# A change to a kernel

A Trainium2 kernel in raw Bass. Each change is traced through the code before it is run; then its result is given, and at the end why.

## The inputs

The reference program's inputs, by name, type and shape:

~~~text
x: float32 [4, 512, 512]
itok_BxS_13_99985: int32 [4, 512]
ctx_2048: float32 [4, 512, 512]
L0_ffn_norm_w: float32 [512]
L0_ffn_gate_w: float32 [32, 512]
L0_ffn_w13: float32 [32, 512, 512]
L0_ffn_w2: float32 [32, 256, 512]
L0_ffn_shared_gate_w: float32 [512, 256]
L0_ffn_shared_up_w: float32 [512, 256]
L0_ffn_shared_down_w: float32 [256, 512]
~~~

## The kernel

This version passes the check below. Parts that the changes do not touch are left out, as marked.

~~~python
from contextlib import ExitStack
import concourse.bass as bass
from concourse import mybir
F32 = mybir.dt.float32
F32R = mybir.dt.float32r
BF16 = mybir.dt.bfloat16
I32 = mybir.dt.int32
U32 = mybir.dt.uint32
ALU = mybir.AluOpType
ACT = mybir.ActivationFunctionType
AX = mybir.AxisListType
P = 128
D = 512
C = D // P
TOKENS = 2048
G = TOKENS // P
E1 = 4
VOCAB = 25000
PER_EXPERT = VOCAB // E1
E2 = 32
K = 4
INNER = 256
CI = INNER // P
CAP = 2 * TOKENS * K // E2
MAX1 = 20
MAX2 = 96
MIN_PAIRS = 8
BACK1 = 7
BACK2 = 3
BACK_ADD = 8
RING = 4
MIN_QUADS = MIN_PAIRS // 2
TILE_BASE = P
STEP_PAIRS1 = MAX1 // 2 + 1
STEP_PAIRS = MAX2 // 2 + 1
STEP_ADDS = (MAX2 + BACK_ADD) // 2 + 1
PAD = P
LN_EPS = 1e-5
RMS_EPS = 1e-6
W_SETS = 3
HL = C + CI
GROUPS = G // RING - 1
WARM = 24
class Memory:
    pass
class Tile:
    def __init__(self, pair, off):
        self.off = off
        self.n = 2 * pair + off
        self.half = pair + off // 2
        self.par = off % 2
class Slot:
    def __init__(self, quad, off, rel):
        self.rel = rel
        self.n = RING * quad + off
        self.par = off % 2
        self.ring = off % RING
        self.turn = quad + off // RING
def wait(eng, sem, value):
    if isinstance(value, int) and value <= 0:
        return
    eng.wait_ge(sem, value)
# ... lines 63 to 86 left out
    def body(quad):
        for u in range(RING // 2):
            look(2 * quad + u)
            for b in range(2):
                for part, s in skews:
                    t = Slot(quad, 2 * u + b - s, b - s)
                    if not isinstance(t.n, int) or t.n >= 0:
                        emit(part, t)
# ... lines 95 to 103 left out
class Chain:
    def __init__(self, eng, sem):
        self.eng, self.sem, self.n = eng, sem, 0
    def __call__(self, ins):
        self.n += 1
        ins.then_inc(self.sem, 1)
        self.eng.wait_ge(self.sem, self.n)
def tensors(nc, m, top):
    sb = m.sb
    m.ident = sb("ident", [P, P], F32, top)
    m.before = sb("before", [P, P], F32, top)
    m.ones = sb("ones", [P, P], F32, top)
    m.ones_b = sb("ones_b", [P, P], BF16, top)
    m.before_b = sb("before_b", [P, P], BF16, top)
    m.iota_row = sb("iota_row", [P, P], F32, top)
    m.part_id = sb("part_id", [P, 1], F32, top)
    m.pad_row = sb("pad_row", [P, 1], F32, top)
    m.minus_half = sb("minus_half", [P, 2], F32, top)
    m.tokcol = sb("tokcol", [P, G], F32, top)
    m.normw = sb("normw", [P, D], F32, top)
    m.ghl = sb("ghl", [P, C, 2 * E2], F32R, top)
    m.gather1 = sb("gather1", [P, MAX1], I32, top)
    m.scatter1 = sb("scatter1", [P, MAX1], I32, top)
    m.tab1 = sb("tab1", [1, 2, STEP_PAIRS1], I32, top)
    m.gather2 = sb("gather2", [P, MAX2 + RING], I32, top)
    m.scatter2 = sb("scatter2", [P, MAX2], I32, top)
    m.weight2 = sb("weight2", [P, MAX2], F32, top)
    m.tab2 = sb("tab2", [1, 4, STEP_ADDS], I32, top)
    m.topw = sb("topw", [P, G, K], F32, top)
    m.last_part = sb("last_part", [P, P], F32, top)
    m.sidx1 = sb("sidx1", [P, 4], I32, top)
    m.spare = sb("spare", [P, 2], F32, top)
    m.wh_s = sb("wh_s", [P, HL, D], F32R, top)
# ... lines 137 to 139 left out
def number_of_pairs(eng, entry, most):
    return eng.value_load(entry, min_val=0, max_val=most // 2 - MIN_PAIRS) + MIN_PAIRS
def number_of_quads(eng, entry):
    return eng.value_load(entry, min_val=0, max_val=MAX2 // RING - MIN_QUADS) + MIN_QUADS
def pack(dve, k, packed, entries, back, base, pairs):
    if len(entries.shape) == 3:
        two = entries.rearrange("p r (q b) -> p r b q", b=2)
        digit = lambda i: two[:, :, i % 2, i // 2:i // 2 + pairs]
    else:
        two = entries.rearrange("p (q b) -> p b q", b=2)
        digit = lambda i: two[:, i % 2, i // 2:i // 2 + pairs]
    k(dve.tensor_copy(packed, digit(back)))
    for i in range(back - 1, -1, -1):
        k(dve.scalar_tensor_tensor(out=packed, in0=packed, scalar=float(base), in1=digit(i), op0=ALU.mult, op1=ALU.add))
def looked_up(eng, row, back, base, found):
    def look(pair):
        v = eng.value_load(row[:, bass.ds(pair, 1)], min_val=0, max_val=base ** (back + 1) - 1)
        for i in range(back + 1):
            found[i - back] = (v // base ** i) % base
    return look
def semaphores(nc, stack, prefix, names):
    return {n: stack.enter_context(nc.semaphore(prefix + n)) for n in names}
def three_products(pe, acc, left_hi, left_lo, right_hi, right_lo, start, stop):
    pe.matmul(acc, left_hi, right_hi, start=start, stop=False)
    pe.matmul(acc, left_hi, right_lo, start=False, stop=False)
    return pe.matmul(acc, left_lo, right_hi, start=False, stop=stop)
def keep_busy(pe, m, acc, times):
    for _ in range(times):
        pe.matmul(acc[:, 0:P], m.ones_b[:], m.before_b[:], start=True, stop=True)
def build(nc, m):
    with ExitStack() as top:
        m.sb = lambda name, shape, dt, stack: stack.enter_context(nc.sbuf_tensor(name, shape, dt))
        tensors(nc, m, top)
        m.s = {n: top.enter_context(nc.semaphore(n)) for n in (
            "consts", "chain0", "chain1", "ctx_hi", "ctx_split", "gate_hi", "gate_split", "counted",
            "onehot", "table", "tid_loaded", "norm_loaded", "gate_loaded", "sh_loaded", "sh_hi", "prefix", "zero_pad",
            "ctx_loaded0", "ctx_loaded1", "ctx_loaded2", "ctx_loaded3", "carried", "sh_lo", "listed", "ranked", "counts",
            "rows0", "rows1", "rows2", "rows3", "stored0", "stored1", "spread", "spread_row", "early")}
        m.carry = lambda eng: eng.sem_inc(m.s["carried"], 1)
        m.top = top
        m.block = top.enter_context(nc.Block())
        with ExitStack() as st:
            m.cth = m.sb("cth", [P, E1, C, D], F32R, st)
            m.ctl = m.sb("ctl", [P, E1, C, D], F32R, st)
            context(nc, m)
        with ExitStack() as st:
            m.wh = m.sb("wh", [P, W_SETS, HL, D], F32R, st)
            m.wl = m.sb("wl", [P, W_SETS, HL, D], F32R, st)
            m.raw = m.sb("raw", [P, 2, HL, D], F32, st)
            shared_routing_and_experts(nc, m)
def context(nc, m):
    with ExitStack() as st:
        def sb(name, shape, dt=F32):
            return m.sb(name, shape, dt, st)
        def ps(name, shape):
            return st.enter_context(nc.psum_tensor(name, shape, F32))
# ... lines 196 to 201 left out
        KEPT = 8
# ... lines 203 to 222 left out
        ps_prefix, ps_table = (ps(n, [P, D]) for n in ("ps_prefix", "ps_table"))
        ps_cnt, ps_rank = ps_prefix[:, 0:E1], ps_prefix[:, E1:E1 + G * E1]
        ps_list = ps_table[:, 0:2 * MAX1]
        ps_spread = ps_prefix[0:1, P:(1 + GROUPS) * P].rearrange("p (q n) -> p q n", q=GROUPS)
        SHARED = 8
        STATIC = 12
        spread = sb("spread", [P, GROUPS])
        furthest = sb("furthest", [1, 3, GROUPS])
        before_last = sb("before_last", [1, 1])
        sraw = sb("sraw", [P, HL, D])
        graw = sb("graw", [P, C, E2])
        zeros = m.both[:, RING * D:]
        slope = sb("slope", [P, 2])
        offset = sb("offset", [P, 2])
        tidi = sb("tidi", [P, G], I32)
        tidf = sb("tidf", [P, G])
        M = sb("M1", [P, G, E1], BF16)
        reach = sb("reach1", [P, E1 + 1, G])
        slots = sb("slots1", [P, G, E1])
        row = sb("row1", [P, 8, E1])
        rowi = sb("row1i", [P, E1], I32)
        sel = sb("sel1", [P, 4, G])
        seli = sb("sel1i", [P, 3, G], I32)
        HOT = P + 2 * MAX1
        hot = xr[:].rearrange("p k n -> p (k n)").bitcast(BF16)[:, 0:G * HOT].rearrange("p (g n) -> p g n", g=G)
        first_of = sb("first_of", [P, G])
        tabf = sb("tab1f", [P, 3, MAX1])
        cmp = sb("cmp1", [1, MAX1 + 1, E1])
        tbf = sb("tb1f", [1, 2, BACK1 + MAX1 + 1])
        block = m.block
        def moving(n):
            return not isinstance(n, int) or n >= STATIC
        def slot(t):
            return t.n if isinstance(t.n, int) and t.n < RING else t.par
        def last(t):
            return t.off >= -2
        def final(t):
            return t.off == -1
        def room(t):
            return t.par if last(t) else 2 + t.par
        def emptied(eng, t):
            if not last(t):
                wait(eng, hbs[room(t)], 16 * t.half)
        def landed(eng, t):
            eng.wait_ge(gx[slot(t)], 16 if isinstance(t.n, int) and t.n < RING else 16 * t.half)
        def in_front(n):
            if not isinstance(n, int) or n > RING - 1:
                return ()
            return {0: (0,), 1: (1, 2, 3), 2: (), 3: ()}[n]
        def piece(n):
            return slice(2 * (n - SHARED), 2 * (n - SHARED) + 2)
        @block.sync
        def _(sp):
# ... lines 276 to 280 left out
            for q in gx:
                sp.wait_ge(q, 16)
            sp.dma_start(m.normw[:], m.norm_w.to_broadcast([P, D])).then_inc(m.s["norm_loaded"], 16)
            sp.dma_start(sraw[:, 0:C, 0:INNER], m.sg.rearrange("(c p) n -> p c n", p=P)).then_inc(m.s["sh_loaded"], 16)
            sp.dma_start(sraw[:, 0:C, INNER:D], m.su.rearrange("(c p) n -> p c n", p=P)).then_inc(m.s["sh_loaded"], 16)
# ... lines 286 to 288 left out
            sp.wait_ge(m.s["zero_pad"], 16)
            sp.wait_ge(m.s["early"], 1)
            tiles = number_of_pairs(sp, m.tab1[0:1, 1, 0:1], MAX1) * 2
            reach, one, both = ([sp.value_load(m.tab1[0:1, 1, 1 + i * GROUPS + q:2 + i * GROUPS + q], min_val=low, max_val=high)
                                 for q in range(GROUPS)] for i, (low, high) in enumerate(((2, MAX1), (0, 1), (0, 1))))
            def stored(sp, q):
                sp.wait_ge(m.s["stored0"], 16 * ((reach[q] + 1) // 2))
                sp.wait_ge(m.s["stored1"], 16 * (reach[q] // 2))
                sp.wait_ge(m.stored_last[0], 16 * one[q] + 16)
                sp.wait_ge(m.stored_last[1], 16 * both[q] + 16)
            m.stored = stored
            sp.wait_ge(s["stat1"], tiles)
            sp.wait_ge(s["xr"], tiles)
            sp.wait_ge(s["h"], tiles)
            m.carry(sp)
            m.stored(sp, 0)
            for i in range(RING):
                sp.dma_start(m.tokens[:, i], m.hb_dram[i * P:(i + 1) * P, 0:D]).then_inc(m.s[f"rows{i}"], 16)
        @block.gpsimd
        def _(pool):
            k = Chain(pool, m.s["chain0"])
            k(nc.gpsimd.memset(m.ones[:], 1.0))
            nc.gpsimd.memset(m.ones_b[:], 1.0)
            nc.gpsimd.affine_select(out=m.ident[:], in_=m.ones[:], compare_op=ALU.is_equal, fill=0.0, base=0,
                                    pattern=[[-1, P]], channel_multiplier=1)
            k(nc.gpsimd.affine_select(out=m.before[:], in_=m.ones[:], compare_op=ALU.is_gt, fill=0.0, base=0,
                                      pattern=[[1, P]], channel_multiplier=-1))
            nc.gpsimd.tensor_copy(m.before_b[:], m.before[:])
            nc.gpsimd.iota(m.iota_row[:], pattern=[[1, P]], base=0, channel_multiplier=0,
                           allow_small_or_imprecise_dtypes=True)
            nc.gpsimd.iota(m.tokcol[:], pattern=[[P, G]], base=1, channel_multiplier=1,
                           allow_small_or_imprecise_dtypes=True)
            nc.gpsimd.iota(first_of[:], pattern=[[P, G]], base=0, channel_multiplier=0,
                           allow_small_or_imprecise_dtypes=True)
            nc.gpsimd.iota(m.pad_row[:], pattern=[[0, 1]], base=TOKENS + 1, channel_multiplier=1,
                           allow_small_or_imprecise_dtypes=True).then_inc(m.s["consts"], 1)
            nc.gpsimd.iota(m.part_id[:], pattern=[[0, 1]], base=0, channel_multiplier=1,
                           allow_small_or_imprecise_dtypes=True)
            nc.gpsimd.affine_select(out=m.last_part[:], in_=m.ones[:], compare_op=ALU.is_equal, fill=0.0, base=1 - P,
                                    pattern=[[0, P]], channel_multiplier=1)
            nc.gpsimd.memset(m.minus_half[:], -0.5)
            k(nc.gpsimd.memset(zeros, 0.0))
            pool.sem_inc(m.s["consts"], 1)
            def pairs():
                pool.wait_ge(m.s["listed"], 2)
                return number_of_pairs(pool, m.tab1[0:1, 1, 0:1], MAX1)
            def emit(part, t):
                if part == "gather" and isinstance(t.n, int) and t.n < RING:
                    pool.wait_ge(m.s["listed"], 1)
                    for n in in_front(t.n):
                        pool.indirect_dma_start(xg[:, n], None, m.x, bass.IndirectOffsetOnAxis(ap=m.gather1[:, n:n + 1], axis=0)
                                                ).then_inc(gx[n], 16)
                elif part == "gather":
                    left = t.n - RING if isinstance(t.n, int) and t.n < RING + 2 else t.n - 2
                    pool.wait_ge(s["xr"], left + 1)
                    pool.wait_ge(s["h"], left + 1)
                    pool.wait_ge(gx[t.par], 16 * (t.half - 1))
                    if moving(t.n):
                        pool.wait_ge(s["gi"], t.n - STATIC + 1)
# ... lines 348 to 352 left out
                elif part == "rstd1":
                    pool.wait_ge(s["mv1"], t.n + 1)
                    wait(pool, s["h"], t.n - 1)
                    m.carry(pool)
                    nc.gpsimd.tensor_scalar(rs1[:, t.par, 0:1], mv[:, 0, t.par, 1:2], 1.0, LN_EPS, ALU.mult, ALU.add).then_inc(s["var1"], 1)
                    pool.wait_ge(s["var1"], t.n + 1)
                    nc.gpsimd.tensor_tensor(rs1[:, t.par, 1:2], rs1[:, t.par, 0:1], m.minus_half[:, 0:1], ALU.pow).then_inc(s["rstd1"], 1)
                    pool.wait_ge(s["rstd1"], t.n + 1)
                    m.carry(pool)
                    nc.gpsimd.tensor_scalar(rs1[:, t.par, 2:3], mv[:, 0, t.par, 0:1], rs1[:, t.par, 1:2], -1.0,
                                            ALU.mult, ALU.mult).then_inc(s["bias1"], 1)
                elif part == "rstd2":
# ... lines 365 to 367 left out
                    pool.wait_ge(s["var2"], t.n + 1)
                    nc.gpsimd.tensor_tensor(rs2[:, t.par, 2:4], rs2[:, t.par, 0:2], m.minus_half[:], ALU.pow).then_inc(s["rstd2"], 1)
                    pool.wait_ge(s["rstd2"], t.n + 1)
                    m.carry(pool)
# ... lines 372 to 374 left out
                elif part == "scatter":
                    emptied(pool, t)
                    if final(t):
# ... lines 378 to 382 left out
                        nc.gpsimd.tensor_scalar(hb[:, room(t), 1], x1[:, t.par], affine[:, t.par, 0:1], affine[:, t.par, 1:2],
                                                ALU.mult, ALU.add).then_inc(s["base"], 1)
                        pool.wait_ge(m.s["norm_loaded"], 16)
                        pool.wait_ge(s["x2"], t.n + 1)
                        m.carry(pool)
                        nc.gpsimd.tensor_tensor(hb[:, room(t), 0], x2[:, t.par], m.normw[:], ALU.mult).then_inc(s["hn"], 1)
                    pool.wait_ge(s["si"], t.n + 1)
                    pool.wait_ge(s["hn"], t.n + 1)
                    pool.wait_ge(s["base"], t.n + 1)
                    m.carry(pool)
                    pool.indirect_dma_start(m.hb_dram, bass.IndirectOffsetOnAxis(ap=sidx[:, room(t):room(t) + 1], axis=0),
                                            hb[:, room(t)].rearrange("p a n -> p (a n)"), None,
                                            bounds_check=TOKENS - 1, oob_is_err=False).then_inc(hbs[room(t)], 16)
            pipeline(pool, pairs, [("rstd1", 2), ("scatter", 9), ("rstd2", 7), ("gather", 0)], emit)
        @block.tensor
        def _(pe):
            pe.wait_ge(m.s["consts"], 1)
            pe.wait_ge(m.s["counted"], 1)
            for g in range(G):
                mm = pe.matmul(ps_cnt, m.ones_b[:], M[:, g, :], start=(g == 0), stop=(g == G - 1))
            mm.then_inc(m.s["counts"], 1)
            pe.matmul(ps_rank, m.before_b[:], M[:].rearrange("p g e -> p (g e)"), start=True, stop=False, skip_group_check=True)
            for g in range(1, G):
                mm = pe.matmul(ps_rank[:, g * E1:], m.ones_b[:], M[:, 0:G - g].rearrange("p g e -> p (g e)"), start=False,
                               stop=(g == G - 1), skip_group_check=True)
            mm.then_inc(m.s["ranked"], 1)
            for i in range(G):
                pe.wait_ge(m.s["onehot"], i // C + 1)
                mm = pe.matmul(ps_list, hot[:, i, 0:P], hot[:, i, P:], start=(i == 0), stop=(i == G - 1))
            mm.then_inc(m.s["table"], 1)
            pe.wait_ge(m.s["spread"], 1)
            for q in range(GROUPS):
                mm = pe.matmul(ps_spread[:, q], spread[:, q:q + 1], m.ident[:], start=True, stop=True)
            mm.then_inc(m.s["spread_row"], 1)
            pe.wait_ge(m.s["listed"], 2)
            pairs = number_of_pairs(pe, m.tab1[0:1, 1, 0:1], MAX1)
            expert = {}
            def turn(dst, src):
                for c in range(C):
                    mm = pe.transpose(dst[:, c * P:(c + 1) * P], src[:, c * P:(c + 1) * P], m.ident[:])
                return mm
            def product(dst, hi, lo, t):
                e = bass.ds(expert[t.off], 1)
                for c in range(C):
                    mm = three_products(pe, dst[:], hi[:, t.par, c], lo[:, t.par, c], m.cth[:, e, c, :], m.ctl[:, e, c, :],
                                        c == 0, c == C - 1)
                return mm
# ... lines 430 to 454 left out
        def _(act):
            def high(e):
                act.wait_ge(m.s[f"ctx_loaded{e}"], 16)
                nc.scalar.activation(m.cth[:, e], craw[:, e], ACT.Copy).then_inc(m.s["ctx_hi"], 1)
# ... lines 459 to 468 left out
            def emit(part, t):
# ... lines 470 to 499 left out
                elif part == "x2":
# ... lines 501 to 504 left out
                    nc.scalar.activation(x2[:, t.par], x1[:, t.par], ACT.Identity, bias=affine[:, t.par, 2:3],
                                         scale=rs2[:, t.par, 3:4]).then_inc(s["x2"], 1)
                elif part == "base":
                    act.wait_ge(s["affine"], t.n + 1)
                    emptied(act, t)
                    nc.scalar.activation(hb[:, room(t), 1], x1[:, t.par], ACT.Identity, bias=affine[:, t.par, 1:2],
                                         scale=affine[:, t.par, 0:1]).then_inc(s["base"], 1)
            pipeline(act, pairs, [("base", 9), ("x2", 8), ("t1hi", 3), ("keep", 2), ("weights", 0), ("h", 2), ("silu", 4), ("t2hi", 5)], emit)
        @block.vector
        def _(dve):
            k = Chain(dve, m.s["chain1"])
            def low(e):
                dve.wait_ge(m.s["ctx_hi"], e + 1)
                dve.tensor_tensor(m.ctl[:, e], craw[:, e], m.cth[:, e].bitcast(F32), ALU.subtract).then_inc(m.s["ctx_split"], 1)
            dve.memset(reach[:, 0, :], 1.0)
            dve.memset(reach[:, E1, :], 0.0)
            dve.memset(row[:, 3, :], 0.0)
            dve.memset(tbf[:], 0.0)
            dve.memset(slope[:, 0:1], 1.0)
            dve.memset(slope[:, 1:2], 1.0 + RMS_EPS)
            dve.memset(offset[:, 0:1], LN_EPS)
            dve.memset(offset[:, 1:2], RMS_EPS * LN_EPS)
            dve.wait_ge(m.s["tid_loaded"], 16)
            k(dve.tensor_copy(tidf[:], tidi[:]))
            for e in range(1, E1):
                ins = dve.tensor_scalar(reach[:, e, :], tidf[:], float(e * PER_EXPERT), None, ALU.is_ge)
            k(ins)
            dve.tensor_tensor(M[:], reach[:, 0:E1, :].rearrange("p e g -> p g e"),
                              reach[:, 1:E1 + 1, :].rearrange("p e g -> p g e"), ALU.subtract).then_inc(m.s["counted"], 1)
            dve.wait_ge(m.s["counts"], 1)
            dve.wait_ge(m.s["ranked"], 1)
            k(dve.tensor_scalar(row[:, 1, :], ps_cnt, 1.0, float(P - 1), ALU.max, ALU.add))
            k(dve.tensor_copy(rowi[:], row[:, 1, :]))
            k(dve.tensor_scalar(rowi[:], rowi[:], 7, None, ALU.logical_shift_right))
            k(dve.tensor_copy(row[:, 2, :], rowi[:]))
            k(dve.tensor_tensor_scan(row[:, 4, :], row[:, 2, :], row[:, 3, :], 0.0, ALU.add, ALU.add))
            k(dve.tensor_tensor(row[:, 5, :], row[:, 4, :], row[:, 2, :], ALU.subtract))
            k(dve.tensor_scalar(row[:, 6, :], row[:, 5, :], float(P), None, ALU.mult))
            k(dve.tensor_tensor(slots[:], ps_rank.rearrange("p (g e) -> p g e", g=G), row[:, 6:7, :].to_broadcast([P, G, E1]), ALU.add))
            k(dve.tensor_tensor(slots[:], slots[:], M[:], ALU.mult))
            k(dve.tensor_reduce(sel[:, 0, :], slots[:], AX.X, ALU.add))
            k(dve.tensor_copy(seli[:, 0, :], sel[:, 0, :]))
            dve.tensor_scalar(seli[:, 1, :], seli[:, 0, :], 7, None, ALU.logical_shift_right)
            k(dve.tensor_scalar(seli[:, 2, :], seli[:, 0, :], P - 1, None, ALU.bitwise_and))
            dve.tensor_copy(sel[:, 1, :], seli[:, 1, :])
            k(dve.tensor_copy(sel[:, 2, :], seli[:, 2, :]))
            dve.wait_ge(m.s["consts"], 1)
            def column(ap, n):
                return ap.rearrange("p (g o) -> p g o", o=1).to_broadcast([P, ap.shape[1], n])
            k(dve.tensor_tensor(hot[:, :, P + MAX1:], m.iota_row[:, 0:MAX1].rearrange("p (o n) -> p o n", o=1).to_broadcast([P, G, MAX1]),
                                column(sel[:, 1, :], MAX1), ALU.is_equal))
            dve.tensor_scalar(hot[:, :, P:P + MAX1], hot[:, :, P + MAX1:], m.tokcol[:, 0:1], None, ALU.mult)
            dve.tensor_tensor(hot[:, :, P + MAX1:], hot[:, :, P + MAX1:], column(first_of[:], MAX1), ALU.mult)
            for i in range(0, G, C):
                dve.tensor_tensor(hot[:, i:i + C, 0:P], m.iota_row[:].rearrange("p (o n) -> p o n", o=1).to_broadcast([P, C, P]),
                                  column(sel[:, 2, i:i + C], P), ALU.is_equal).then_inc(m.s["onehot"], 1)
            dve.tensor_reduce(spread[:], sel[:, 1, 0:GROUPS * RING].rearrange("p (q r) -> p q r", r=RING), AX.X, ALU.max).then_inc(m.s["spread"], 1)
            dve.wait_ge(m.s["table"], 1)
            k(dve.tensor_scalar(tabf[:, 0, :], ps_list[:, 0:MAX1], 0.0, m.pad_row[:, 0:1], ALU.is_equal, ALU.mult))
            k(dve.scalar_tensor_tensor(out=tabf[:, 1, :], in0=ps_list[:, 0:MAX1], scalar=-1.0, in1=tabf[:, 0, :],
                                       op0=ALU.add, op1=ALU.add))
            k(dve.tensor_tensor(tabf[:, 2, :], tabf[:, 1, :], ps_list[:, MAX1:], ALU.add))
            dve.tensor_scalar(m.gather1[:], tabf[:, 2, :], float(TOKENS - 1), None, ALU.min).then_inc(m.s["listed"], 1)
            dve.tensor_copy(m.scatter1[:], tabf[:, 2, :])
            k(dve.tensor_tensor(cmp[:], m.iota_row[0:1, 0:MAX1 + 1].rearrange("p (n o) -> p n o", o=1).to_broadcast([1, MAX1 + 1, E1]),
                                row[0:1, 4:5, :].to_broadcast([1, MAX1 + 1, E1]), ALU.is_ge))
            k(dve.tensor_reduce(tbf[:, 0, BACK1:], cmp[:], AX.X, ALU.add))
            k(dve.tensor_scalar(tbf[:, 0, :], tbf[:, 0, :], float(E1 - 1), None, ALU.min))
            pack(dve, k, tbf[:, 1, 0:STEP_PAIRS1], tbf[:, 0, :], BACK1, E1, STEP_PAIRS1)
            k(dve.tensor_copy(m.tab1[:, 0, :], tbf[:, 1, 0:STEP_PAIRS1]))
            k(dve.tensor_scalar(tbf[:, 1, 0:1], row[0:1, 4, E1 - 1:E1], float(1 - 2 * MIN_PAIRS), None, ALU.add))
            k(dve.tensor_copy(m.tab1[:, 1, 0:1], tbf[:, 1, 0:1]))
            dve.tensor_scalar(m.tab1[:, 1, 0:1], m.tab1[:, 1, 0:1], 1, None, ALU.logical_shift_right).then_inc(m.s["listed"], 1)
            dve.wait_ge(m.s["listed"], 2)
            pairs = number_of_pairs(dve, m.tab1[0:1, 1, 0:1], MAX1)
            def front_stats(n):
                dve.wait_ge(gx[n], 16)
                wait(dve, s["bias1"], n - 1)
                dve.bn_stats(stat[:, 0, n % 2, :], xg[:, n]).then_inc(s["stat1"], 1)
                dve.wait_ge(s["stat1"], n + 1)
                dve.bn_aggr(mv[:, 0, n % 2, :], stat[:, 0, n % 2, :]).then_inc(s["mv1"], 1)
            def emit(part, t):
# ... lines 587 to 598 left out
                elif part == "weights":
                    if isinstance(t.n, int):
                        if t.n == 5:
                            low(3)
                        if t.n == 6:
                            dve.wait_ge(m.s["gate_hi"], 1)
                            dve.tensor_tensor(m.ghl[:, :, E2:], graw[:], m.ghl[:, :, 0:E2].bitcast(F32),
                                              ALU.subtract).then_inc(m.s["gate_split"], 1)
                        if t.n == 7:
                            dve.wait_ge(m.s["spread_row"], 1)
                            k(dve.tensor_reduce(furthest[:, 0], ps_spread, AX.X, ALU.max))
                            k(dve.tensor_scalar(furthest[:, 1], furthest[:, 0], 1.0, 2.0, ALU.add, ALU.max))
# ... lines 611 to 613 left out
                            dve.tensor_scalar(m.tab1[:, 1, 1 + GROUPS:1 + 2 * GROUPS], furthest[:, 2], 1.0, None, ALU.is_ge)
                            dve.tensor_scalar(m.tab1[:, 1, 1 + 2 * GROUPS:1 + 3 * GROUPS], furthest[:, 2], 2.0, None, ALU.is_ge).then_inc(m.s["early"], 1)
                        if SHARED <= t.n < SHARED + HL // 2:
                            dve.wait_ge(m.s["sh_hi"], t.n - SHARED + 1)
                            dve.tensor_tensor(m.wl_s[:, piece(t.n)], sraw[:, piece(t.n)], m.wh_s[:, piece(t.n)].bitcast(F32),
                                              ALU.subtract).then_inc(m.s["sh_lo"], 1)
                elif part == "stats1":
                    if isinstance(t.n, int) and t.n < RING:
# ... lines 622 to 641 left out
                elif part == "t1lo":
                    dve.wait_ge(s["t1hi"], t.n + 1)
                    dve.tensor_tensor(htl[:, t.par].rearrange("p c n -> p (c n)"), ps_t1[:],
                                      hth[:, t.par].rearrange("p c n -> p (c n)").bitcast(F32), ALU.subtract).then_inc(s["t1lo"], 1)
                elif part == "t2lo":
                    dve.wait_ge(s["t2hi"], t.n + 1)
                    dve.tensor_tensor(atl[:, t.par].rearrange("p c n -> p (c n)"), ps_t2[:],
                                      ath[:, t.par].rearrange("p c n -> p (c n)").bitcast(F32), ALU.subtract).then_inc(s["t2lo"], 1)
                elif part == "x1":
                    dve.wait_ge(s["g2"], t.n + 1)
                    dve.wait_ge(s["xr"], t.n + 1)
                    wait(dve, s["base"], t.n - 1)
                    kept = xr[:, bass.ds(t.n % KEPT, 1), :]
                    dve.tensor_tensor(x1[:, t.par:t.par + 1, :], kept, ps_y[t.par][:].rearrange("p (o n) -> p o n", o=1),
# ... lines 656 to 677 left out
def hots_of(i):
    done = lambda n: min(G, (3 * n) // 2)
    return range(done(i - 2), done(i - 1)) if i >= 2 else range(0)
def shared_routing_and_experts(nc, m):
    with ExitStack() as st:
        def sb(name, shape, dt=F32):
            return m.sb(name, shape, dt, st)
        def ps(name, shape):
            return st.enter_context(nc.psum_tensor(name, shape, F32))
# ... lines 687 to 691 left out
        LOAN = HL * D // (2 * C * P)
        PIECES = HL // 2
        TILED = 12
        SPARE = 6
        EARLY = 5
        with ExitStack() as lent:
            spare_tiles = m.sb("spare_tiles", [P, SPARE, D], F32, lent)
        hot = sb("r_hot", [P, 2 * K, P + 3 * MAX2], F32R)
# ... lines 700 to 714 left out
        M = sb("r_m", [P, G, E2], BF16)
# ... lines 716 to 723 left out
        row = sb("r_row", [P, 8, E2])
        cols = sb("r_cols", [P, 3])
        rowi = sb("r_rowi", [P, E2], I32)
        sel = sb("r_sel", [P, 3, G, K])
        seli = m.normw[:, 0:3 * G * K].bitcast(I32).rearrange("p (r g k) -> p r g k", r=3, g=G)
# ... lines 729 to 733 left out
        LATE = G - 2
        apart = row[0:1].rearrange("p a e -> p (a e)")[:, 0:2 * STEP_ADDS]
        alike = m.before[0:1, 0:2 * STEP_ADDS]
        STATIC_ADDS = (BACK_ADD + 2 * RING - 1) // RING * RING
# ... lines 738 to 748 left out
        ROWS = {"rows_a": slice(0, 2), "rows_b": slice(2, 4), "rows_c": slice(4, 6)}
        ps_t = [ps(f"sps_t{i}", [P, D]) for i in range(2)]
        ps_gu = [ps(f"sps_gu{i}", [P, D]) for i in range(2)]
        ps_y, ps_table, ps_rank, ps_cols = (ps(n, [P, D]) for n in ("sps_y", "sps_table", "sps_rank", "sps_cols"))
# ... lines 753 to 755 left out
        ps_cnt = ps_cols[:, 0:E2]
# ... lines 757 to 761 left out
        def place(i):
            if 2 * RING <= i < 2 * RING + SPARE:
                return spare_tiles[:, i - 2 * RING], s[f"lent{i - 2 * RING}"], 16
            n = i if i < 2 * RING else i - SPARE
            return xg[:, n % RING], gx[n % RING], 16 * (n // RING + 1)
        def before(i):
            return i - RING if i < 2 * RING else i - RING - SPARE
        def halves(q):
            if q >= LOAN:
                return xth[:, q - LOAN], xtl[:, q - LOAN]
            part = slice(q * 2 * C * P, (q + 1) * 2 * C * P)
            return [w[:, W_SETS - 1].rearrange("p r n -> p (r n)")[:, part].rearrange("p (j c n) -> p j c n", j=2, c=C)
                    for w in (m.wh, m.wl)]
        def y_slot(i):
            return i % 2 if i < G - 3 else i - (G - 3) + 2
        def y_bank(i):
            return ps_rank if i == LATE else ps_y
        def y_turn(i):
            return i // 2 if i < G - 3 else 0
        def turned_hi(i):
            return halves(i // 2)[0][:, i % 2]
        def turned_lo(i):
            return halves(i // 2)[1][:, i % 2]
        def piece(n):
            return n // PIECES, list(ROWS)[n % PIECES]
        @block.sync
        def _(sp):
# ... lines 789 to 806 left out
            for i in range(RING):
                rows = slice(i * TOKENS // RING, (i + 1) * TOKENS // RING)
                sp.dma_start(m.out[rows, :], m.hb_dram[rows, D:2 * D]).then_inc(s["base"], 16)
            def load(n, par, free):
                ex = bass.ds(n, 1)
                for i, (part, rows) in enumerate(ROWS.items()):
                    sp.wait_ge(*free(part, i))
                    sp.dma_start(m.raw[:, par, rows], m.experts_w[ex].rearrange("o p r n -> p (o r) n")[:, rows]).then_inc(raw[par][part], 16)
            def first_split(x):
                return lambda part, i: (s["w_lo"], x * PIECES + i + 1)
            def split_of(x):
                return lambda part, i: (e["lo_" + part], x + 1)
            load(W_SETS - 1, 0, first_split(0))
            sp.wait_ge(s["base"], 16 * RING)
            load(W_SETS, 1, first_split(1))
            load(W_SETS + 1, 0, split_of(W_SETS - 1))
# ... lines 823 to 830 left out
        def _(pool):
            k_ = Chain(pool, s["pchain"])
            for q in range(EARLY):
# ... lines 834 to 840 left out
                k_(nc.gpsimd.tensor_tensor(two[:, :, rows, :], oh[:, 0:2, rows, :], oh[:, 2:4, rows, :], ALU.add))
                nc.gpsimd.tensor_tensor(M[:, rows, :], two[:, 0, rows, :], two[:, 1, rows, :], ALU.add).then_inc(s["marked"], 1)
            pool.wait_ge(s["base"], 16 * RING)
            def first_rows(n):
                pool.indirect_dma_start(e_xg[:, n], None, hn_rows, bass.IndirectOffsetOnAxis(ap=m.gather2[:, n:n + 1], axis=0)
                                        ).then_inc(e_gx[n], 16)
# ... lines 847 to 862 left out
            def look(pair, rel=-BACK_ADD):
                v = pool.value_load(m.tab2[0:1, 3, bass.ds(pair, 1)], min_val=RING * TILE_BASE + RING, max_val=TILE_BASE * TILE_BASE - 1)
                first[rel], first[rel + 1] = v % TILE_BASE, v // TILE_BASE
            def look_at_end(pair):
                for i in range(BACK_ADD // 2):
                    look(pair + i, 2 * i - BACK_ADD)
# ... lines 869 to 898 left out
        def _(pe):
            def turn(dst, src, n):
                for c in range(n):
                    mm = pe.transpose(dst[:, c * P:(c + 1) * P], src[:, c * P:(c + 1) * P], m.ident[:])
                return mm
            def logits(q):
                pe.wait_ge(s["t1lo"], 2 * q + 2)
                wait(pe, s["lrow"], q - 1)
                hi, lo = halves(q)
                acc = ps_gu[q % 2][0:E2, 0:2 * P].rearrange("p (j n) -> p j n", j=2)
                for c in range(C):
                    mm = three_products(pe, acc, m.ghl[:, c, 0:E2], m.ghl[:, c, E2:], hi[:, :, c], lo[:, :, c], c == 0, c == C - 1)
                mm.then_inc(s["logits"], 1)
            def back(q):
                pe.wait_ge(s["lrow"], q + 1)
                wait(pe, s["shifted"], q - 1)
                for j in range(2):
                    mm = pe.transpose(logit[q % 2][:, j], lraw[:, q % 2, j * P:(j + 1) * P], m.ident[0:E2, 0:E2])
                mm.then_inc(s["back"], 1)
# ... lines 918 to 934 left out
            def g1(i):
                wait(pe, s["a"], i - 1)
                for c in range(C):
                    if i == LATE and c == C // 2:
                        for g in hots_of(TILED):
                            table(g)
                    mm = three_products(pe, ps_gu[i % 2][:], turned_hi(i)[:, c], turned_lo(i)[:, c], m.wh_s[:, c], m.wl_s[:, c],
                                        c == 0, c == C - 1)
                mm.then_inc(s["g1"], 1)
            def t2(i):
                pe.wait_ge(s["a"], i + 1)
                wait(pe, s["t2lo"], i - 1)
                turn(ps_t[i % 2], a[:, i % 2], CI).then_inc(s["t2"], 1)
            def g2(i):
                pe.wait_ge(s["t2lo"], i + 1)
                if i != LATE:
                    wait(pe, s["y"], min(i, LATE))
                for c in range(CI):
                    mm = three_products(pe, y_bank(i)[:], ath[:, i % 2, c], atl[:, i % 2, c], m.wh_s[:, C + c], m.wl_s[:, C + c],
                                        c == 0, c == CI - 1)
                mm.then_inc(s["g2"], 1)
            def table(g):
                for i in range(K):
                    pe.wait_ge(s["hot"], g * K + i + 1)
                    pe.matmul(ps_r, hot[:, g % 2 * K + i, 0:P], hot[:, g % 2 * K + i, P:], start=(g == 0 and i == 0),
                              stop=(g == G - 1 and i == K - 1)).then_inc(s["table"], 1)
# ... lines 961 to 972 left out
            for i in range(2, G + 2):
# ... lines 974 to 979 left out
                if i == TILED:
                    pe.wait_ge(s["tile_col"], 1)
                    pe.matmul(ps_e, cols[:, 0:1], m.ident[:], start=True, stop=True)
                    pe.matmul(ps_first, cols[:, 1:2], m.ident[:], start=True, stop=True)
                    pe.matmul(ps_over, over_col, m.ident[:], start=True, stop=True).then_inc(s["tile_row"], 1)
                if i == LATE:
                    pe.wait_ge(s["slots"], 1)
                    pe.matmul(ps_last, m.last_part[:], tabf[:, 1, :], start=True, stop=True).then_inc(s["last_row"], 1)
                if i == G + 1:
                    pe.wait_ge(e_gx[0], 16)
# ... lines 990 to 1111 left out
        def _(dve):
            k_ = Chain(dve, s["chain"])
            def over_tokens(ap):
                return ap.to_broadcast([P, G, E2])
            def shift(q):
                dve.wait_ge(s["back"], q + 1)
                k_(dve.tensor_reduce(red[:, 2 * q:2 * q + 2], logit[q % 2], AX.X, ALU.max))
                wait(dve, s["exp"], q - 1)
                dve.tensor_tensor(logits[:, q % 2], logit[q % 2], red[:, 2 * q:2 * q + 2].rearrange("p (j o) -> p j o", o=1).to_broadcast([P, 2, E2]),
                                  ALU.subtract).then_inc(s["shifted"], 1)
            def top(q):
                dve.wait_ge(s["exp"], q + 1)
                for j in range(2):
                    last = dve.max(top8[:, 2 * q + j, :], prob[:, q % 2, j])
                k_(last)
                dve.max_index(idx8[:, 2 * q, :], top8[:, 2 * q, :], prob[:, q % 2, 0])
                dve.max_index(idx8[:, 2 * q + 1, :], top8[:, 2 * q + 1, :], prob[:, q % 2, 1]).then_inc(s["top"], 1)
            for q in range(G // 2 + 4):
                if 3 <= q < G // 2 + 3:
                    shift(q - 3)
                if q < G // 2:
                    if q == LOAN + 1:
                        dve.wait_ge(m.c["hn"], m.dve_tiles)
                        dve.wait_ge(m.c["base"], m.dve_tiles)
                        m.carry(dve)
                    for i in (2 * q, 2 * q + 1):
                        dve.wait_ge(s["t1hi"], i + 1)
                        dve.tensor_tensor(turned_lo(i).rearrange("p c n -> p (c n)"), turned[i % RING][:],
                                          turned_hi(i).rearrange("p c n -> p (c n)").bitcast(F32), ALU.subtract).then_inc(s["t1lo"], 1)
                if q >= 4:
                    top(q - 4)
            dve.wait_ge(s["top"], G // 2)
            def low_a(i):
                dve.wait_ge(s["sil"], i + 1)
                dve.tensor_tensor(a[:, i % 2], a[:, i % 2], ps_gu[i % 2][:, INNER:D], ALU.mult).then_inc(s["a"], 1)
            def t2lo(i):
                dve.wait_ge(s["t2hi"], i + 1)
                dve.tensor_tensor(atl[:, i % 2].rearrange("p c n -> p (c n)"), ps_t[i % 2][:, 0:INNER],
                                  ath[:, i % 2].rearrange("p c n -> p (c n)").bitcast(F32), ALU.subtract).then_inc(s["t2lo"], 1)
            def low_piece(n):
                x, part = piece(n)
                rows = ROWS[part]
                dve.wait_ge(s["w_hi"], n + 1)
                dve.tensor_tensor(m.wl[:, x, rows], m.raw[:, x, rows], m.wh[:, x, rows].bitcast(F32), ALU.subtract).then_inc(s["w_lo"], 1)
            def one_hot(g):
                base = g % 2 * K
                wait(dve, s["table"], (g - 1) * K)
                dve.tensor_tensor(hot[:, base:base + K, 0:P], m.iota_row[:].rearrange("p (o n) -> p o n", o=1).to_broadcast([P, K, P]),
                                  sel[:, 2, g].rearrange("p (k o) -> p k o", o=1).to_broadcast([P, K, P]), ALU.is_equal)
                for k in range(K):
                    dve.scalar_tensor_tensor(out=hot[:, base + k, P:].rearrange("p (v n) -> p v n", v=3),
                                             in0=m.iota_row[:, 0:MAX2].rearrange("p (o n) -> p o n", o=1).to_broadcast([P, 3, MAX2]),
                                             scalar=sel[:, 1, g, k:k + 1],
                                             in1=slotval[:, g, k].rearrange("p (v o) -> p v o", o=1).to_broadcast([P, 3, MAX2]),
                                             op0=ALU.is_equal, op1=ALU.mult).then_inc(s["hot"], 1)
            rest = slice(2 * EARLY, G)
            dve.tensor_copy(eid[:, rest], idx8[:, rest])
# ... lines 1169 to 1238 left out
            dve.scalar_tensor_tensor(out=tabf[:, 1, :], in0=ps_r[:, 0:MAX2], scalar=-1.0, in1=tabf[:, 0, :],
                                     op0=ALU.add, op1=ALU.add).then_inc(s["slots"], 1)
            dve.wait_ge(s["slots"], 1)
            k_(dve.tensor_tensor(over[:, 4, :], over[:, 1, :], tabf[:, 1, :], ALU.mult))
            dve.wait_ge(s["last_row"], 1)
# ... lines 1244 to 1247 left out
            dve.memset(m.gather2[:, MAX2:], 0)
            dve.tensor_scalar(m.gather2[:, 0:MAX2], tabf[:, 2, :], float(TOKENS - 1), 2.0, ALU.min, ALU.mult).then_inc(e["listed"], 1)
            k_(dve.tensor_copy(tabf[:, 0, :], ps_r[:, MAX2:2 * MAX2]))
            dve.tensor_tensor(apart[:, BACK_ADD + 1:BACK_ADD + MAX2], ps_last[0:1, 1:], tabf[0:1, 1, 0:MAX2 - 1], ALU.is_lt)
# ... lines 1252 to 1271 left out
            dve.tensor_tensor(e_xtl[:, 0].rearrange("p c n -> p (c n)"), e_t1[0][:],
                              e_xth[:, 0].rearrange("p c n -> p (c n)").bitcast(F32), ALU.subtract).then_inc(e["t1lo"], 1)
            quads = number_of_quads(dve, m.tab2[0:1, 2, 0:1])
            for part in ROWS:
                dve.sem_inc(e["lo_" + part], W_SETS - 1)
            split = {}
            def emit(part, t):
# ... lines 1279 to 1289 left out
                elif part == "t1lo":
# ... lines 1291 to 1293 left out
                    dve.tensor_tensor(e_xtl[:, t.par].rearrange("p c n -> p (c n)"), e_t1[t.par][:],
                                      e_xth[:, t.par].rearrange("p c n -> p (c n)").bitcast(F32), ALU.subtract).then_inc(e["t1lo"], 1)
                elif part == "t2lo":
                    dve.wait_ge(e["t2hi"], t.n + 1)
                    dve.tensor_tensor(atl[:, t.par].rearrange("p c n -> p (c n)"), e_t2[:, 0:INNER],
                                      ath[:, t.par].rearrange("p c n -> p (c n)").bitcast(F32), ALU.subtract).then_inc(e["t2lo"], 1)
                elif part == "apart":
                    if isinstance(t.n, int) and t.n == len(ROWS):
# ... lines 1302 to 1309 left out
                elif part == "third":
                    if isinstance(t.n, int) and t.n < len(ROWS):
                        third = list(ROWS)[t.n]
                        dve.wait_ge(e["hi_" + third], W_SETS)
                        dve.tensor_tensor(m.wl[:, W_SETS - 1, ROWS[third], :], m.raw[:, 0, ROWS[third], :],
                                          m.wh[:, W_SETS - 1, ROWS[third], :].bitcast(F32), ALU.subtract).then_inc(e["lo_" + third], 1)
                elif part in ROWS:
                    x = split[t.rel]
                    w = bass.ds(x % W_SETS, 1)
                    with dve.If(x > 0):
                        dve.wait_ge(e["hi_" + part], x + 1)
                        dve.tensor_tensor(m.wl[:, w, ROWS[part], :], m.raw[:, bass.ds(x % 2, 1), ROWS[part], :],
                                          m.wh[:, w, ROWS[part], :].bitcast(F32), ALU.subtract).then_inc(e["lo_" + part], 1)
            pipeline4(dve, quads, [("index", -RING), ("t1lo", 0), ("rows_c", 3), ("rows_a", 1), ("a", 1), ("t2lo", 2), ("rows", 3), ("rows_b", 2), ("third", 0), ("apart", 0)], emit,
                     looked_up(dve, m.tab2[0:1, 1, :], BACK2, E2, split))
def kernel(x, itok_BxS_13_99985, ctx_2048, L0_ffn_norm_w, L0_ffn_gate_w, L0_ffn_w13, L0_ffn_w2,
# ... lines 1326 to 1336 left out
    given = {n: nc.dram_tensor(n, a.shape, mybir.dt.from_np(a.dtype), kind="ExternalInput").ap() for n, a in arrays.items()}
# ... lines 1338 to 1342 left out
    m.out = nc.dram_tensor("out", (TOKENS + PAD, D), F32, kind="ExternalOutput").ap()
    m.hb_dram = nc.dram_tensor("hb_dram", (TOKENS, 2 * D), F32, kind="Internal").ap()
# ... lines 1345 to 1348 left out
~~~

## The check

Each version is built for the chip and then run in the instruction-level simulator with its race detector on. The run must end, and the outputs must be finite and agree with the reference within bounds. A version can fail by a data race, a semaphore race, a deadlock, NaN or inf, wrong values, a read of memory that it has not written, or a refusal by the build. The simulator fills memory that was never written with NaN and refuses most reads of bytes that still belong to an earlier tile.

## Change 1, to the kernel above

~~~diff
--- before.py
+++ after.py
@@ -37,6 +37,8 @@
 PAD = P
 LN_EPS = 1e-5
 RMS_EPS = 1e-6
+WHOLE = 1.5 * 2 ** 23
+BELOW_HALF = 0.5 - 0.5 / P
 W_SETS = 3
 HL = C + CI
 GROUPS = G // RING - 1
@@ -116,6 +118,7 @@
     m.ones_b = sb("ones_b", [P, P], BF16, top)
     m.before_b = sb("before_b", [P, P], BF16, top)
     m.iota_row = sb("iota_row", [P, P], F32, top)
+    m.minus_part = sb("minus_part", [P, P], BF16, top)
     m.part_id = sb("part_id", [P, 1], F32, top)
     m.pad_row = sb("pad_row", [P, 1], F32, top)
     m.minus_half = sb("minus_half", [P, 2], F32, top)
@@ -174,7 +177,7 @@
             "consts", "chain0", "chain1", "ctx_hi", "ctx_split", "gate_hi", "gate_split", "counted",
             "onehot", "table", "tid_loaded", "norm_loaded", "gate_loaded", "sh_loaded", "sh_hi", "prefix", "zero_pad",
             "ctx_loaded0", "ctx_loaded1", "ctx_loaded2", "ctx_loaded3", "carried", "sh_lo", "listed", "ranked", "counts",
-            "rows0", "rows1", "rows2", "rows3", "stored0", "stored1", "spread", "spread_row", "early")}
+            "rows0", "rows1", "rows2", "rows3", "stored0", "stored1", "spread", "spread_row", "early", "columns", "scaled")}
         m.carry = lambda eng: eng.sem_inc(m.s["carried"], 1)
         m.top = top
         m.block = top.enter_context(nc.Block())
@@ -240,12 +243,11 @@
         reach = sb("reach1", [P, E1 + 1, G])
         slots = sb("slots1", [P, G, E1])
         row = sb("row1", [P, 8, E1])
-        rowi = sb("row1i", [P, E1], I32)
         sel = sb("sel1", [P, 4, G])
-        seli = sb("sel1i", [P, 3, G], I32)
         HOT = P + 2 * MAX1
         hot = xr[:].rearrange("p k n -> p (k n)").bitcast(BF16)[:, 0:G * HOT].rearrange("p (g n) -> p g n", g=G)
         first_of = sb("first_of", [P, G])
+        iota_tiles = sb("iota_tiles", [P, MAX1])
         tabf = sb("tab1f", [P, 3, MAX1])
         cmp = sb("cmp1", [1, MAX1 + 1, E1])
         tbf = sb("tb1f", [1, 2, BACK1 + MAX1 + 1])
@@ -314,12 +316,15 @@
             k(nc.gpsimd.affine_select(out=m.before[:], in_=m.ones[:], compare_op=ALU.is_gt, fill=0.0, base=0,
                                       pattern=[[1, P]], channel_multiplier=-1))
             nc.gpsimd.tensor_copy(m.before_b[:], m.before[:])
-            nc.gpsimd.iota(m.iota_row[:], pattern=[[1, P]], base=0, channel_multiplier=0,
-                           allow_small_or_imprecise_dtypes=True)
+            k(nc.gpsimd.iota(m.iota_row[:], pattern=[[1, P]], base=0, channel_multiplier=0,
+                             allow_small_or_imprecise_dtypes=True))
             nc.gpsimd.iota(m.tokcol[:], pattern=[[P, G]], base=1, channel_multiplier=1,
                            allow_small_or_imprecise_dtypes=True)
             nc.gpsimd.iota(first_of[:], pattern=[[P, G]], base=0, channel_multiplier=0,
                            allow_small_or_imprecise_dtypes=True)
+            nc.gpsimd.iota(iota_tiles[:], pattern=[[1, MAX1]], base=int(WHOLE), channel_multiplier=0,
+                           allow_small_or_imprecise_dtypes=True)
+            nc.gpsimd.tensor_scalar(m.minus_part[:], m.iota_row[:], -1.0 / P, None, ALU.mult)
             nc.gpsimd.iota(m.pad_row[:], pattern=[[0, 1]], base=TOKENS + 1, channel_multiplier=1,
                            allow_small_or_imprecise_dtypes=True).then_inc(m.s["consts"], 1)
             nc.gpsimd.iota(m.part_id[:], pattern=[[0, 1]], base=0, channel_multiplier=1,
@@ -329,6 +334,10 @@
             nc.gpsimd.memset(m.minus_half[:], -0.5)
             k(nc.gpsimd.memset(zeros, 0.0))
             pool.sem_inc(m.s["consts"], 1)
+            pool.wait_ge(m.s["columns"], 1)
+            k(nc.gpsimd.tensor_scalar(hot[:, :, P:P + MAX1], hot[:, :, P + MAX1:], m.tokcol[:, 0:1], None, ALU.mult))
+            nc.gpsimd.tensor_tensor(hot[:, :, P + MAX1:], hot[:, :, P + MAX1:],
+                                    first_of[:].rearrange("p (g o) -> p g o", o=1).to_broadcast([P, G, MAX1]), ALU.mult).then_inc(m.s["scaled"], 1)
             def pairs():
                 pool.wait_ge(m.s["listed"], 2)
                 return number_of_pairs(pool, m.tab1[0:1, 1, 0:1], MAX1)
@@ -406,6 +415,7 @@
                 mm = pe.matmul(ps_rank[:, g * E1:], m.ones_b[:], M[:, 0:G - g].rearrange("p g e -> p (g e)"), start=False,
                                stop=(g == G - 1), skip_group_check=True)
             mm.then_inc(m.s["ranked"], 1)
+            pe.wait_ge(m.s["scaled"], 1)
             for i in range(G):
                 pe.wait_ge(m.s["onehot"], i // C + 1)
                 mm = pe.matmul(ps_list, hot[:, i, 0:P], hot[:, i, P:], start=(i == 0), stop=(i == G - 1))
@@ -518,7 +528,7 @@
                 dve.tensor_tensor(m.ctl[:, e], craw[:, e], m.cth[:, e].bitcast(F32), ALU.subtract).then_inc(m.s["ctx_split"], 1)
             dve.memset(reach[:, 0, :], 1.0)
             dve.memset(reach[:, E1, :], 0.0)
-            dve.memset(row[:, 3, :], 0.0)
+            dve.memset(row[:, 3, :], -WHOLE)
             dve.memset(tbf[:], 0.0)
             dve.memset(slope[:, 0:1], 1.0)
             dve.memset(slope[:, 1:2], 1.0 + RMS_EPS)
@@ -533,32 +543,28 @@
                               reach[:, 1:E1 + 1, :].rearrange("p e g -> p g e"), ALU.subtract).then_inc(m.s["counted"], 1)
             dve.wait_ge(m.s["counts"], 1)
             dve.wait_ge(m.s["ranked"], 1)
-            k(dve.tensor_scalar(row[:, 1, :], ps_cnt, 1.0, float(P - 1), ALU.max, ALU.add))
-            k(dve.tensor_copy(rowi[:], row[:, 1, :]))
-            k(dve.tensor_scalar(rowi[:], rowi[:], 7, None, ALU.logical_shift_right))
-            k(dve.tensor_copy(row[:, 2, :], rowi[:]))
+            k(dve.tensor_scalar(row[:, 1, :], ps_cnt, 1.0, 1.0 / P, ALU.max, ALU.mult))
+            k(dve.tensor_scalar(row[:, 2, :], row[:, 1, :], BELOW_HALF, WHOLE, ALU.add, ALU.add))
             k(dve.tensor_tensor_scan(row[:, 4, :], row[:, 2, :], row[:, 3, :], 0.0, ALU.add, ALU.add))
-            k(dve.tensor_tensor(row[:, 5, :], row[:, 4, :], row[:, 2, :], ALU.subtract))
-            k(dve.tensor_scalar(row[:, 6, :], row[:, 5, :], float(P), None, ALU.mult))
-            k(dve.tensor_tensor(slots[:], ps_rank.rearrange("p (g e) -> p g e", g=G), row[:, 6:7, :].to_broadcast([P, G, E1]), ALU.add))
+            k(dve.scalar_tensor_tensor(out=row[:, 6, :], in0=row[:, 2, :], scalar=WHOLE, in1=row[:, 4, :], op0=ALU.subtract, op1=ALU.subtract))
+            k(dve.scalar_tensor_tensor(out=slots[:], in0=ps_rank.rearrange("p (g e) -> p g e", g=G), scalar=1.0 / P,
+                                       in1=row[:, 6:7, :].to_broadcast([P, G, E1]), op0=ALU.mult, op1=ALU.subtract))
             k(dve.tensor_tensor(slots[:], slots[:], M[:], ALU.mult))
             k(dve.tensor_reduce(sel[:, 0, :], slots[:], AX.X, ALU.add))
-            k(dve.tensor_copy(seli[:, 0, :], sel[:, 0, :]))
-            dve.tensor_scalar(seli[:, 1, :], seli[:, 0, :], 7, None, ALU.logical_shift_right)
-            k(dve.tensor_scalar(seli[:, 2, :], seli[:, 0, :], P - 1, None, ALU.bitwise_and))
-            dve.tensor_copy(sel[:, 1, :], seli[:, 1, :])
-            k(dve.tensor_copy(sel[:, 2, :], seli[:, 2, :]))
+            k(dve.tensor_scalar(sel[:, 1, :], sel[:, 0, :], -BELOW_HALF, WHOLE, ALU.add, ALU.add))
             dve.wait_ge(m.s["consts"], 1)
+            ins = dve.scalar_tensor_tensor(out=sel[:, 2, :], in0=sel[:, 1, :], scalar=WHOLE, in1=sel[:, 0, :], op0=ALU.subtract, op1=ALU.subtract)
             def column(ap, n):
                 return ap.rearrange("p (g o) -> p g o", o=1).to_broadcast([P, ap.shape[1], n])
-            k(dve.tensor_tensor(hot[:, :, P + MAX1:], m.iota_row[:, 0:MAX1].rearrange("p (o n) -> p o n", o=1).to_broadcast([P, G, MAX1]),
-                                column(sel[:, 1, :], MAX1), ALU.is_equal))
-            dve.tensor_scalar(hot[:, :, P:P + MAX1], hot[:, :, P + MAX1:], m.tokcol[:, 0:1], None, ALU.mult)
-            dve.tensor_tensor(hot[:, :, P + MAX1:], hot[:, :, P + MAX1:], column(first_of[:], MAX1), ALU.mult)
-            for i in range(0, G, C):
-                dve.tensor_tensor(hot[:, i:i + C, 0:P], m.iota_row[:].rearrange("p (o n) -> p o n", o=1).to_broadcast([P, C, P]),
-                                  column(sel[:, 2, i:i + C], P), ALU.is_equal).then_inc(m.s["onehot"], 1)
-            dve.tensor_reduce(spread[:], sel[:, 1, 0:GROUPS * RING].rearrange("p (q r) -> p q r", r=RING), AX.X, ALU.max).then_inc(m.s["spread"], 1)
+            dve.tensor_tensor(hot[:, :, P + MAX1:], iota_tiles[:].rearrange("p (o n) -> p o n", o=1).to_broadcast([P, G, MAX1]),
+                              column(sel[:, 1, :], MAX1), ALU.is_equal).then_inc(m.s["columns"], 1)
+            k(ins)
+            for i in range(G):
+                one = dve.tensor_scalar(hot[:, i, 0:P], m.minus_part[:], sel[:, 2, i:i + 1], None, ALU.is_equal)
+                if i % C == C - 1:
+                    one.then_inc(m.s["onehot"], 1)
+            k(dve.tensor_scalar(sel[:, 0, :], sel[:, 1, :], WHOLE, None, ALU.subtract))
+            dve.tensor_reduce(spread[:], sel[:, 0, 0:GROUPS * RING].rearrange("p (q r) -> p q r", r=RING), AX.X, ALU.max).then_inc(m.s["spread"], 1)
             dve.wait_ge(m.s["table"], 1)
             k(dve.tensor_scalar(tabf[:, 0, :], ps_list[:, 0:MAX1], 0.0, m.pad_row[:, 0:1], ALU.is_equal, ALU.mult))
             k(dve.scalar_tensor_tensor(out=tabf[:, 1, :], in0=ps_list[:, 0:MAX1], scalar=-1.0, in1=tabf[:, 0, :],
~~~

### Trace

1. Hunks in order.
- Constants `WHOLE` = 12582912 and `BELOW_HALF` = 0.5 − 0.5/128 = 0.49609375.
- New top-level `minus_part`, BF16 [128,128], 256 bytes per partition.
- New semaphores `columns` and `scaled`.
- `rowi` (16 bytes) and `seli` (192 bytes) go; `iota_tiles` (80 bytes) comes.
- Pool: `iota_row` is chained, `iota_tiles` and `minus_part` are written, and after `consts` two scaling operations on `hot` follow.
- PE: a wait on `scaled` before the list matmuls.
- Vector: `row[:, 3]` becomes −WHOLE, integer shifts become float rounding, `columns` is raised, the one-hot becomes sixteen instructions, and `sel[:, 0]` is rewritten for `spread`.

2. Tile count. `row[:, 1]` is max(cnt, 1)/128, exact for counts up to 2048. `row[:, 2]` adds 0.49609375, then WHOLE. The ulp in [2^23, 2^24) is 1, so the second add rounds to an integer.
- cnt 1: 0.0078 + 0.4961 = 0.5039, rounds to 1.
- cnt 128: 1.4961, rounds to 1.
- cnt 129: 1.5039, rounds to 2.
No tie occurs, because every sum is an odd multiple of 1/256 and 0.5 is not. The result is WHOLE + ceil(cnt/128), as the old add-127-and-shift gave.

3. The scan. With `row[:, 3]` = −WHOLE the state becomes (state + WHOLE + n) − WHOLE. For n = 4, 5 the states are 4, then WHOLE + 9 − WHOLE = 9; all stay below 2^24. `row[:, 4]` is therefore the same inclusive count as before, and the later readers, `cmp` and `m.tab1[:, 1, 0:1]`, see plain integers. The memset of `row[:, 3]` lies several chained instructions earlier on the same engine. `row[:, 5]` is no longer written; no printed line reads it.

4. Does the slot keep its sign? `row[:, 6]` = (row2 − WHOLE) − row4 = n − cumulative, the negative of the expert's first tile. `slots` = rank/128 − row6 = rank/128 + first tile. Its PSUM input is only `in0`; `in1` is SBUF, so the one-PSUM-tensor rule of the Trainium skill's page "PSUM — Partial Sum Buffer" holds. Masking by `M` and reducing leaves s = slot/128, exact.

5. Floor and remainder. `sel[:, 1]` = s − 0.49609375 + WHOLE.
- slot 0: −0.4961, giving WHOLE.
- slot 127: 0.4961, giving WHOLE.
- slot 128: 0.5039, giving WHOLE + 1.
`sel[:, 2]` = (sel1 − WHOLE) − s, which is −r/128; for slot 130 that is 1 − 1.015625 = −2/128. `minus_part` holds −i/128 for i up to 127, seven significant bits, exact in BF16. For i = 0 it is −0.0 against +0.0; as a numeric equality those are equal. `iota_tiles` holds WHOLE + 0..19, exact in F32, so its comparison with `sel[:, 1]` picks the tile.

6. Who writes `minus_part` and `iota_tiles` before the Vector engine reads them? Pool writes both before the `pad_row` iota that increments `consts`. `minus_part` reads `iota_row`, which now carries `k(...)`, so the cross-core warning for Pool does not bite. A Q7 core takes its instructions in FIFO order, and the `pad_row` increment needs all eight cores, so every core has passed its share of the earlier two. Vector executes `dve.wait_ge(m.s["consts"], 1)` before `sel[:, 2]`, hence before `iota_tiles` and `minus_part` are read. That closes it.

7. `ins` and `k(ins)`. `sel[:, 2]` is issued, then the columns operation, then `k(ins)` attaches the increment to the former and waits. The columns operation reads `sel[:, 1]`, already covered by its own `k`. The one-hot loop reads `sel[:, 2, i:i + 1]` as a pointer scalar, the stale case the Vector page measures; the `k(ins)` wait precedes it.

8. Pool's use of `hot`. `columns` rises when the Vector instruction writing `hot[:, :, P + MAX1:]` completes; Pool waits for 1. First it writes `hot[:, :, P:P + MAX1]` from it times `tokcol` column 0 (p + 1, at most 128). `k` waits, then the in-place product with `first_of` (at most 1920 = 15·128) overwrites the source. Both are exact in BF16, and all operands lie in SBUF. `tokcol` and `first_of` were written earlier by Pool, before the waited `k(memset(zeros))`, which every core reaches after them.

9. Does Vector collide with Pool in `hot`? Vector writes columns 0:128 of each group of 168; Pool touches 128:168. Bytes are disjoint: group 0 is bytes 0–255 against 256–335, group 15 starts at 5040. Vector has no later access to 128:168. Between Vector's one-hot writes and Pool's accesses to `hot` in SBUF a race needs a shared byte, and none exists.

10. PE. It waits `scaled` ≥ 1, then `onehot` ≥ i//4 + 1. The second Pool operation follows `k` on the first, so `scaled` covers both column blocks. `onehot` rises on i = 3, 7, 11, 15, four increments, and the last wait asks 15//4 + 1 = 4. Group 0 is covered by the increment on i = 3, because the Vector queue is strict FIFO and its output passes one pipeline in order.

11. Could the new waits form a cycle? Pool's wait needs `columns`; Vector needs `counts`, `ranked` and `consts` ≥ 1; PE raises the first two after `consts` ≥ 1 and `counted`. `consts` rises before Pool blocks. `scaled` needs only Pool and `columns`. `listed`, which Pool waits for later, comes after `table`. The graph runs one way. Left-out lines of `emit` and `tensors` do not enter it.

12. Reuse of `hot` as `xr`. Pool's writes precede `scaled`, then PE's matmuls, `table`, `listed`, and the gather that feeds a tile's `gx`. The `keep` body is left out, but its data cannot exist before that gather lands.

13. `sel[:, 0]` rewrite. Its last reader is the `sel[:, 2]` operation, finished at `k(ins)`. It becomes the plain tile number, is chained, and `spread` reduces the first 12 columns, the same values as the old `sel[:, 1]`.

14. Space and names. The context phase grows by 256 + 80 − 16 − 192 = 128 bytes, the expert phase by 256; the totals are not formable from the printed lines, nor is the total of semaphores. The removed `rowi` and `seli` have no remaining printed use in `context`; the later function defines its own.

15. Weighing. No fault was found. The riskiest new access is Pool's scaling of `hot` between Vector's write and PE's read; `pool.wait_ge(m.s["columns"], 1)` and `pe.wait_ge(m.s["scaled"], 1)` close it. The remaining doubt is the 256 bytes and the large iota base. The forecast is that it passes.

Verdict before the run: it passes the check (chance of passing: 85 in 100).

### Result

The version passed the check. It also gave the right result on a Trainium2 chip.

## Why change 1 passed

A near version failed with a data race:

~~~text
RaceCondition: Single-core race (core 0)
READ(iota_row) without proper synchronization with prior op WRITE(iota_row) which is Pool instruction #11, but this READ is only synchronized with Pool instructions through #9.
Prior Instruction I-203 :  PL Iota out=[dt.float32@iota_row_set:[[128, 128], [1, 128]]] pattern=[[1, 128]] base=0 channel_multiplier=0 
[cut]
~~~

From that version to this one:

~~~diff
--- before.py
+++ after.py
@@ -317,6 +317,6 @@
                                       pattern=[[1, P]], channel_multiplier=-1))
             nc.gpsimd.tensor_copy(m.before_b[:], m.before[:])
-            nc.gpsimd.iota(m.iota_row[:], pattern=[[1, P]], base=0, channel_multiplier=0,
-                           allow_small_or_imprecise_dtypes=True)
+            k(nc.gpsimd.iota(m.iota_row[:], pattern=[[1, P]], base=0, channel_multiplier=0,
+                             allow_small_or_imprecise_dtypes=True))
             nc.gpsimd.iota(m.tokcol[:], pattern=[[P, G]], base=1, channel_multiplier=1,
                            allow_small_or_imprecise_dtypes=True)
~~~

The most exposed new access is the Pool `tensor_scalar` that writes `m.minus_part` from `m.iota_row`. It stands a few instructions after the iota that writes `m.iota_row`, on the same engine, and before this change no printed Pool instruction read that buffer there. The version wraps that iota as `k(nc.gpsimd.iota(m.iota_row[:], ...))`; `Chain.__call__` attaches an increment to it and makes Pool wait for it.

The near version differs only in lacking that `k(...)`. Its message says a read of `iota_row` is "only synchronized with Pool instructions through #9", while the iota is Pool #11. The reader's line is cut; likely it is this `tensor_scalar`, since the last chained instruction before the iota is the one writing `m.before`. The rule comes from the message: for a read after a write on Pool, the checker wants the writer's completion waited for (a wait or an explicit drain), even on one engine. The GPSIMD page states staleness for partitions that a different core wrote. Here both operands start at partition 0 and span 128, so each core reads what it wrote; chip harm from the missing wait was not run.

The other handoffs have waits: `columns` before Pool scales `hot`, `scaled` before the PE list matmuls, and `consts` before Vector reads `m.minus_part` and `iota_tiles`.

The trace in hindsight. Step 6 decided it: it saw that `minus_part` reads `iota_row` and that the iota "now carries `k(...)`", which is the line the near version lacks. Step 15 nevertheless ranked the scaling of `hot` as riskiest; its waits `columns` and `scaled` do close it. The recounts agree: 129/128 + 0.49609375 = 1.50390625 gives 2, slot 127 gives tile 0, slot 130 gives −2/128, and the context phase grows by 256 + 80 − 16 − 192 = 128 bytes. Step 12 rested partly on the left-out `keep` lines, and step 14 left the space and semaphore totals open; the pass settles that the build accepts both, and the large iota base. The separate chip run gave the right result.

To carry over. When a change adds a Pool instruction that reads a buffer another Pool instruction has just written, check that the writer's completion is waited for between them, since the checker did not accept program order on Pool here.
